# A change to a kernel

A Trainium2 kernel in raw Bass. Each change is traced through the code before it is run; then its result is given, and at the end why.

## The inputs

From the reference program:

~~~python
kernel_name = 'mk_seq_postln_d1_jaxref_r8_343fdb'
_drawn_inputs = setup_inputs
def setup_inputs(seed: int=0):
    np.random.seed(seed)
    _w = jnp.asarray
    def _L0_attn_setup():
        import jax, jax.numpy as jnp
        import numpy as np
        NUM_HEADS = 16
        HIDDEN = 128
        HEAD_DIM = HIDDEN // NUM_HEADS
        B, L = (2, 256)
        key = jax.random.key(seed)
        ks = jax.random.split(key, 5)
        scale = 1.0 / np.sqrt(HIDDEN)
        return {'x': jax.random.normal(ks[0], (B, L, HIDDEN), dtype=jnp.float32), 'Wq': jax.random.normal(ks[1], (HIDDEN, HIDDEN), dtype=jnp.float32) * scale, 'Wk': jax.random.normal(ks[2], (HIDDEN, HIDDEN), dtype=jnp.float32) * scale, 'Wv': jax.random.normal(ks[3], (HIDDEN, HIDDEN), dtype=jnp.float32) * scale, 'Wo': jax.random.normal(ks[4], (HIDDEN, HIDDEN), dtype=jnp.float32) * scale}
    _L0_attn_in = _L0_attn_setup()
    def _L0_ffn_setup():
        import jax, jax.numpy as jnp
        import numpy as np
        B, L, D = (2, 128, 128)
        HID, E, K = (256, 8, 2)
        key = jax.random.key(seed)
        ks = jax.random.split(key, 4)
        std = 0.02
        return {'x': jax.random.normal(ks[0], (B, L, D), dtype=jnp.float32), 'router_scale': jnp.ones((D,), dtype=jnp.float32), 'router_w': jax.random.normal(ks[1], (D, E), dtype=jnp.float32) * std, 'gating_w': jax.random.normal(ks[2], (E, 2, HID, D), dtype=jnp.float32) * std, 'linear_w': jax.random.normal(ks[3], (E, HID, D), dtype=jnp.float32) * std, 'per_expert_scale': jnp.ones((E,), dtype=jnp.float32)}
    _L0_ffn_in = _L0_ffn_setup()
    _d = {'L0_attn_x': _L0_attn_in['x'], 'L0_attn_Wq': _L0_attn_in['Wq'], 'L0_attn_Wk': _L0_attn_in['Wk'], 'L0_attn_Wv': _L0_attn_in['Wv'], 'L0_attn_Wo': _L0_attn_in['Wo'], 'L0_ffn_router_scale': _L0_ffn_in['router_scale'], 'L0_ffn_router_w': _L0_ffn_in['router_w'], 'L0_ffn_gating_w': _L0_ffn_in['gating_w'], 'L0_ffn_linear_w': _L0_ffn_in['linear_w'], 'L0_ffn_per_expert_scale': _L0_ffn_in['per_expert_scale']}
    _x0 = _d['L0_attn_x']
    _d['L0_attn_x'] = jax.random.normal(jax.random.fold_in(jax.random.key(seed), 1), (1, 2048, 128), dtype=_x0.dtype)
    del _x0
    return _d
def setup_inputs(seed=0):
    import zlib
    import numpy as np
    out = dict(_drawn_inputs(seed))
    spreads = {'L0_ffn_router_scale': (1.0, 0.6), 'L0_ffn_per_expert_scale': (1.0, 0.6)}
    factors = {'L0_attn_Wq': 3.459,
     'L0_ffn_router_w': 8.0,
     'L0_ffn_gating_w': 8.0,
     'L0_ffn_linear_w': 8.0}
    for name, (base, spread) in spreads.items():
        noise = np.random.default_rng([zlib.crc32(name.encode()), seed]).standard_normal(out[name].shape)
        drawn = base * np.exp(spread * noise) if base else spread * noise
        out[name] = jnp.asarray(drawn.astype(out[name].dtype))
    for name, factor in factors.items():
        out[name] = (out[name] * factor).astype(out[name].dtype)
    return out
~~~

## The kernel

This version passes the check below. Parts that the changes do not touch are left out, as marked.

~~~python
from contextlib import ExitStack
import concourse.bass as bass
from concourse import mybir
from concourse.alu_op_type import AluOpType as ALU
F32 = mybir.dt.float32
F32R = mybir.dt.float32r
I32 = mybir.dt.int32
U32 = mybir.dt.uint32
ACT = mybir.ActivationFunctionType
AX = mybir.AxisListType
P = 128
D = 128
T = 2048
CHUNKS = T // P
GROUP = 4
GROUPS = CHUNKS // GROUP
PAIR = 2
PAIRS = CHUNKS // PAIR
PE_PAIRS = (3, 5, 6, 7)
POOL_PAIRS = (1, 2, 4)
V_PAIR = PAIRS - 1
H, HD = 16, 8
HE = HD + 1
KV = H * HE * HD
HEADS = [(0, 6), (6, 12), (12, 16)]
E, K, HID = 8, 2, 256
HB = HID // P
REGION = T + P
SPARE = E * REGION
BUFS = 8
FULL = T * K // P
TILES = FULL + E - 1
ROUNDS, REST = divmod(TILES, BUFS)
NSPARE = TILES - FULL
PADS = E + NSPARE
ROW = D + 2
LN_EPS, RMS_EPS, DEN_MIN = 1e-5, 1e-6, 1e-6
BELOW = -3.0e38
CONST = {}
_at = 0
for _name, _n in (("tri", P), ("stri", P), ("ident", P), ("ones", P), ("block", H * HE), ("desc", GROUP * E),
                  ("tok", K * GROUP), ("ebase", E), ("tile", TILES), ("half", GROUP), ("pad", PADS)):
    CONST[_name] = (_at, _at + _n)
    _at += _n
NCONST = _at
class Steps:
    def __init__(self, eng, sem):
        self.eng, self.sem, self.base, self.n = eng, sem, 0, 0
    def start(self, base):
        self.base, self.n = base, 0
    def ready(self, last=0):
        self.eng.wait_ge(self.sem, self.base + self.n - last)
    def did(self, ins):
        ins.then_inc(self.sem, 1)
        self.n += 1
    def chain(self, ins):
        self.did(ins)
        self.ready()
def build(nc, xT, x, wqkv, wo, rw, rscale, pes, gate_w, lin_w, consts, out):
    zbuf = nc.dram_tensor("zbuf", (SPARE + NSPARE * P, ROW), F32, kind="Internal").ap()
    both = nc.dram_tensor("both", (K * T + PADS * P, D), F32, kind="Internal").ap()
    with ExitStack() as ctx:
        def sb(name, shape, dt=F32):
            return ctx.enter_context(nc.sbuf_tensor(name, shape, dt))
        def bank(name, shape):
            return ctx.enter_context(nc.psum_tensor(name, shape, F32))
        def sem(name):
            return ctx.enter_context(nc.semaphore(name))
        C = sb("C", [P, NCONST])
        def const(name):
            a, b = CONST[name]
            return C[:, a:b]
        w_qkv = sb("w_qkv", [P, 3 * D])
        w_o = sb("w_o", [P, D])
# ... lines 75 to 118 left out
        R = {n: sb("r_" + n, [P, GROUP, E]) for n in names}
# ... lines 120 to 139 left out
        skip = sb("skip", [P, E])
        past = sb("past", [1, TILES, E])
        pskip = sb("pskip", [1, TILES, E])
        te_f = sb("te_f", [1, TILES])
        tr_f = sb("tr_f", [1, TILES])
        tr_g = sb("tr_g", [1, TILES])
        te_g = sb("te_g", [1, TILES])
        tile_e = sb("tile_e", [1, TILES], I32)
        tile_r = sb("tile_r", [1, TILES], I32)
        zin = sb("zin", [P, BUFS, ROW])
        zin_hi = sb("zin_hi", [P, 2, P], F32R)
        zin_lo = sb("zin_lo", [P, 2, P], F32R)
        gelu = sb("gelu", [P, 2, HID])
        act = sb("act", [P, 2, HID])
        actT = sb("actT", [P, 2, HB, P])
        yout = sb("yout", [P, BUFS, D])
        zall = sb("zall", [P, CHUNKS, D])
        pl = sb("pl", [P, CHUNKS, K, D])
# ... lines 158 to 163 left out
        B = [bank(f"bank{i}", [P, 512]) for i in range(8)]
# ... lines 165 to 231 left out
        padded = sem("padded")
        zin_loaded = [sem(f"zin_loaded{j}") for j in range(BUFS)]
        zinTp_done = sem("zinTp_done")
        w_hi_done = sem("w_hi_done")
# ... lines 236 to 243 left out
        yp_done = sem("yp_done")
        yout_done = sem("yout_done")
        placed = [sem(f"placed{j}") for j in range(BUFS)]
        pl_loaded = [sem(f"pl_loaded{g}") for g in range(PAIRS)]
        s1_done = sem("s1_done")
# ... lines 249 to 257 left out
        res_v_done = sem("res_v_done")
        stored = sem("stored")
        pads_done = sem("pads_done")
        scatter_go = sem("scatter_go")
        dve_steps = sem("dve_steps")
        def is_last(g):
            return isinstance(g, int) and g == GROUPS - 1
        def has_own(g):
            return isinstance(g, int) and g == GROUPS - 2
        def rows_of(g):
            return rows2 if has_own(g) else rows
        def slot_of(g):
            return slot2 if has_own(g) else slot
        def wait_for_rows(eng, g):
            if not has_own(g):
                eng.wait_ge(scattered, 16 * (K * GROUP * (g - 1 if is_last(g) else g) + 1))
        def total_of(g):
            c = slice(PAIR * g, PAIR * g + PAIR)
            return sum_ps[g].rearrange("p (c d) -> p c d", d=D) if g in PE_PAIRS else s2[:, c, :]
        def exists(g, m):
            return not isinstance(g, int) or 0 <= GROUP * g + m < CHUNKS
        def groups(eng, step, start=lambda g: None):
            for m in range(-2, 2):
                step(0, m, None)
            for m in range(2, 6):
                step(0, m, None)
            with eng.Fori(1, GROUPS - 1) as g:
                start(g)
                for m in range(2, 6):
                    step(g, m, m - 2)
            start(GROUPS - 1)
            for m in range(2, 6):
                step(GROUPS - 1, m, m - 2)
        def at(k):
            return slice(k, k + 1) if isinstance(k, int) else bass.ds(k, 1)
        def after(eng, signal, count):
            if not (isinstance(count, int) and count <= 0):
                eng.wait_ge(signal, count)
        def tiles(eng, *stages):
            def step(k, n, rounds=0):
                for lag, stage in stages:
                    if not isinstance(k, int) or 0 <= k - lag < TILES:
                        stage(k - lag, (n - lag) % BUFS, rounds + (n - lag) // BUFS)
            for k in range(REST):
                step(k, k)
            with eng.Fori(0, ROUNDS) as i:
                for b in range(BUFS):
                    step(BUFS * i + (REST + b), REST + b, i)
            for k in range(TILES, TILES + max(lag for lag, _ in stages)):
                step(k, k)
        block = ctx.enter_context(nc.Block())
        @block.sync
        def _(sp):
            sp.dma_start(w_qkv[:, :], wqkv).then_inc(w_loaded, 16)
            for j in range(GROUP):
                sp.dma_start(xTs[:, j, :], xT[:, j * P:(j + 1) * P]).then_inc(xT_loaded[j], 16)
                if j == 0:
                    sp.dma_start(C[:, :], consts).then_inc(c_loaded, 16)
            sp.dma_start(w_o[:, :], wo).then_inc(wr_loaded, 16)
            sp.dma_start(w_rs[:, :], rscale).then_inc(z_saved, 16)
            sp.dma_start(pes_b[:, :], pes).then_inc(wr_loaded, 16)
            sp.dma_start(xs[:, :, :], x.rearrange("(c p) d -> p c d", p=P)).then_inc(x_loaded, 16)
            def save_z(g):
                if is_last(g):
                    sp.wait_ge(z_done, GROUP * g + GROUP // 2)
                    sp.wait_ge(v_z_done, GROUP // 2)
                else:
                    sp.wait_ge(z_done, GROUP * g + GROUP)
                sp.dma_start(zall[:, bass.ds(GROUP * g, GROUP), :], zs[:, :, :]).then_inc(z_saved, 16)
            def load(g):
                for j in range(GROUP):
                    n = GROUP * g + j
                    sp.wait_ge(qkv_done, n - GROUP + 1)
                    sp.dma_start(xTs[:, j, :], xT[:, bass.ds(n * P, P)]).then_inc(xT_loaded[j], 16)
                if not isinstance(g, int):
                    save_z(g - 2)
            load(1)
            for i in range(GROUP):
                e = slice(i * E // GROUP, (i + 1) * E // GROUP)
                sp.dma_start(w_g[:, e, :], gate_w.rearrange("p (e h) -> p e h", e=E)[:, e, :])\
                  .then_inc(wg_loaded[i], 16)
            sp.dma_start(w_l[:, :], lin_w).then_inc(wl_loaded, 16)
            with sp.Fori(2, GROUPS) as g:
                load(g)
            save_z(GROUPS - 2)
            save_z(GROUPS - 1)
            sp.wait_ge(cnt_done, 1)
            sp.wait_ge(pads_done, 1)
            end = sp.alloc_register("rows_end")
            for e in range(E):
                sp.reg_load(end, cnt_i[0:1, e:e + 1])
                at = sp.snap(end, min_val=0, max_val=SPARE - P)
                sp.dma_start(zbuf[bass.ds(at, P), :], pads[:, e, :]).then_inc(padded, 16)
            sp.dma_start(zbuf[SPARE:, :].rearrange("(b p) r -> p b r", p=P), pads[:, E:, :]).then_inc(padded, 16)
            sp.wait_ge(table_done, 1)
            first_rows = []
            for b in range(BUFS):
                row = sp.alloc_register(f"tile_row{b}")
                sp.reg_load(row, tile_r[0:1, b:b + 1])
                first_rows.append(sp.snap(row, min_val=0, max_val=SPARE + (NSPARE - 1) * P))
            sp.wait_ge(padded, 16 * (E + 1))
            sp.wait_ge(scattered, 16 * (K * (CHUNKS - GROUP) + 1))
            sp.wait_ge(scattered2, 16 * K * GROUP)
            for b in range(BUFS):
                sp.dma_start(zin[:, b, :], zbuf[bass.ds(first_rows[b], P), :]).then_inc(zin_loaded[b], 16)
            with sp.Fori(1, ROUNDS) as i:
                for b in range(BUFS):
                    k = BUFS * i + b
                    sp.reg_load(row, tile_r[0:1, bass.ds(k, 1)])
                    at = sp.snap(row, min_val=0, max_val=SPARE + (NSPARE - 1) * P)
                    sp.wait_ge(placed[b], 16 * i)
                    sp.dma_start(zin[:, b, :], zbuf[bass.ds(at, P), :]).then_inc(zin_loaded[b], 16)
            for k in range(BUFS * ROUNDS, TILES):
                b = k % BUFS
                sp.reg_load(row, tile_r[0:1, k:k + 1])
                at_row = sp.snap(row, min_val=0, max_val=SPARE + (NSPARE - 1) * P)
                sp.wait_ge(placed[b], 16 * ROUNDS)
                sp.dma_start(zin[:, b, :], zbuf[bass.ds(at_row, P), :]).then_inc(zin_loaded[b], 16)
            for b in range(BUFS):
                sp.wait_ge(placed[b], 16 * (ROUNDS + (b < REST)))
            for g in range(PAIRS):
                a = K * g * PAIR * P
                sp.dma_start(pl[:, g * PAIR:(g + 1) * PAIR, :, :].rearrange("p c k d -> p c (k d)"),
                             both[a:a + K * PAIR * P, :].rearrange("(c p k) d -> p c (k d)", p=P, k=K))\
                  .then_inc(pl_loaded[g], 16)
            for g in range(PAIRS):
                if g == V_PAIR:
                    sp.wait_ge(res_v_done, PAIR)
                else:
                    sp.wait_ge(res_done, PAIR * (g + 1))
                sp.dma_start(out[g * PAIR * P:(g + 1) * PAIR * P, :].rearrange("(c p) d -> p c d", p=P),
                             res[:, g * PAIR:(g + 1) * PAIR, :]).then_inc(stored, 16)
            sp.wait_ge(stored, 16 * PAIRS)
        @block.gpsimd
        def _(pool):
            pool.dma_start(w_r0[:, :], rw).then_inc(scattered, 16)
            pool.memset(v1[:, :, :], 1.0).then_inc(pool_set_up, 1)
            pool.memset(pads[:, :, :], 0.0).then_inc(pool_set_up, 1)
            pool.wait_ge(c_loaded, 16)
            pool.wait_ge(pool_set_up, 2)
            pool.tensor_copy(pads[:, :, D + 1].bitcast(I32), const("pad"))\
                .then_inc(pads_done, 1)
            def outer(g, m):
                n, s = GROUP * g + m, m % GROUP
                pool.wait_ge(phi_done, n + 1)
                after(pool, pre_done, 3 * (n - GROUP + 1))
                a = v1[:, s, :].rearrange("p (h e) -> p h e", e=HE).unsqueeze(3).to_broadcast([P, H, HE, HD])
                b = qk[:, s, D:2 * D].rearrange("p (h d) -> p h d", d=HD).unsqueeze(2).to_broadcast([P, H, HE, HD])
                pool.tensor_tensor(kv[:, s, :].rearrange("p (h e d) -> p h e d", e=HE, d=HD), a, b,
                                   ALU.mult).then_inc(kv_done, 1)
            def norm_pow(g):
                pool.wait_ge(vare_done, g + 1)
                pool.tensor_tensor(rstd[:, :], vare[:, :], const("half"), ALU.pow).then_inc(rstd_done, 1)
            def rms_pow(g):
                pool.wait_ge(zsqe_done, g + 1)
                pool.tensor_tensor(rrms[:, :], zsqe[:, :], const("half"), ALU.pow).then_inc(rrms_done, 1)
            def scatter(g, part=range(GROUP), of_rank=range(K)):
                pool.wait_ge(route_done, g + 1)
                for j in part:
                    pool.wait_ge(rows_done, GROUP * g + j + 1)
                    for r in of_rank:
                        c = r * GROUP + j
                        pool.indirect_dma_start(
                            zbuf, bass.IndirectOffsetOnAxis(ap=slot_of(g)[:, c:c + 1].bitcast(U32), axis=0),
                            rows_of(g)[:, j, r, :], None)\
                            .then_inc(scattered2 if has_own(g) else scattered, 16)
            def step(g, m, route):
                if route == 0:
                    if g >= 2:
                        scatter(g - 2, (0,))
                    norm_pow(g - 1)
                if route == 2:
                    rms_pow(g - 1)
                if exists(g, m + 2):
                    outer(g, m + 2)
                if route == 0 and g >= 2:
                    scatter(g - 2, (1,))
                if route == 2 and g >= 2:
                    scatter(g - 2, (2, 3))
            for m in range(-2, 2):
                step(0, m, None)
            for g in range(GROUPS):
                for m in range(2, 6):
                    step(g, m, m - 2 if g else None)
            last = GROUPS - 1
            norm_pow(last)
            scatter(last - 1, (0,), (0,))
            rms_pow(last)
            scatter(last - 1, (0,), (1,))
            scatter(last - 1, (1, 2, 3))
            scatter(last)
            def place(k, b):
                pool.wait_ge(yout_done, k + 1)
                pool.sem_inc(scatter_go, 1)
                pool.indirect_dma_start(
                    both, bass.IndirectOffsetOnAxis(ap=zin[:, b, D + 1:D + 2].bitcast(U32), axis=0),
                    yout[:, b, :], None).then_inc(placed[b], 16)
            with pool.Fori(0, ROUNDS) as i:
                for b in range(BUFS):
                    place(BUFS * i + b, b)
            for k in range(BUFS * ROUNDS, TILES):
                place(k, k % BUFS)
            def power(g):
                c = slice(PAIR * g, PAIR * g + PAIR)
                pool.wait_ge(fvar_done, g + 1)
                pool.tensor_tensor(frs[:, c], fvar[:, c], const("half")[:, 0:PAIR], ALU.pow).then_inc(frs_done, 1)
            def add(g):
                c = slice(PAIR * g, PAIR * g + PAIR)
                pool.wait_ge(pl_loaded[g], 16)
                pool.tensor_tensor(s1[:, c, :], pl[:, c, 0, :], pl[:, c, 1, :], ALU.add).then_inc(s1_done, 1)
            for g in range(PAIRS + 2):
                if g in POOL_PAIRS:
                    add(g)
                if g >= 2:
                    power(g - 2)
        @block.tensor
        def _(pe):
            def project(g, m):
                n = GROUP * g + m
                pe.wait_ge(xT_loaded[m % GROUP], 16 * (g + m // GROUP + 1))
                after(pe, act_in, 3 * n)
                pe.matmul(qkv_ps[:, 0:3 * D], xTs[:, m % GROUP, :], w_qkv[:, :], start=True, stop=True)\
                  .then_inc(qkv_done, 1)
            def prefix(g, m):
                n, s = GROUP * g + m, m % GROUP
                pe.wait_ge(phi_done, n + 1)
                after(pe, oT_done, n - 1)
                pe.transpose(qT_ps, qk[:, s, 0:D], const("ident")).then_inc(qTp_done, 1)
                pe.wait_ge(kv_done, n + 1)
                for b, (h0, h1) in enumerate(HEADS):
                    after(pe, pre_used, 3 * (n - 1) + b + 1 if not isinstance(g, int) or n else 0)
                    c0, c1 = h0 * HE * HD, h1 * HE * HD
                    pe.matmul(pre_ps[b][:, 0:c1 - c0], const("tri"), kv[:, s, c0:c1], start=True, stop=True)\
                      .then_inc(pre_done, 1)
            def state(g, m):
                n, s = GROUP * g + m, m % GROUP
                pe.wait_ge(state_used, n + 1)
                pe.matmul(state_ps, qk[:, s, D:2 * D], v1[:, s, :], start=False, stop=False,
                          skip_group_check=True).then_inc(state_done, 1)
                pe.wait_ge(qT_done, n + 1)
# ... lines 498 to 500 left out
            def turn_o(g, m):
                n = GROUP * g + m
                pe.wait_ge(o_done, n + 1)
                pe.wait_ge(qT_done, n + 2 if exists(g, m + 1) else CHUNKS)
                pe.transpose(oT_ps, o[:, m % 2, :], const("ident")).then_inc(oTp_done, 1)
            def put_out(g, m):
                n = GROUP * g + m
                after(pe, y_used, n)
                pe.matmul(y_ps, const("ident"), xs[:, at(n), :].rearrange("p c d -> p (c d)"),
                          start=True, stop=False)
                pe.wait_ge(oT_done, n + 1)
                pe.matmul(y_ps, oT[:, m % 2, :], w_o[:, :], start=False, stop=True).then_inc(y_done, 1)
            def turn_z(g):
                pe.wait_ge(z_done, GROUP * g + GROUP)
                for i in range(GROUP):
                    t = pe.transpose(turn_ps[:, i * P:(i + 1) * P], zs[:, i, :], const("ident"))
                t.then_inc(zTp_done, 1)
            def logits(g):
                pe.wait_ge(zT_done, g + 1)
                for i in range(GROUP):
                    t = pe.matmul(lg_ps[:, E * i:E * i + E], zT[:, i, :], w_r[:, :], start=True, stop=True)
                t.then_inc(lg_done, 1)
            def turn_last_z():
                pe.wait_ge(z_done, CHUNKS - GROUP // 2)
                for i in range(GROUP // 2):
                    t = pe.transpose(turn_ps[:, i * P:(i + 1) * P], zs[:, i, :], const("ident"))
                t.then_inc(zTp_done, 1)
                pe.wait_ge(v_z_done, GROUP // 2)
                pe.wait_ge(act_in, 3 * CHUNKS)
                for i in range(GROUP // 2, GROUP):
                    t = pe.transpose(qkv_ps[:, i * P:(i + 1) * P], zs[:, i, :], const("ident"))
                t.then_inc(zTp_done, 1)
            def last_logits():
                for i in range(GROUP):
                    if i % (GROUP // 2) == 0:
                        pe.wait_ge(zT_done, GROUPS + i // (GROUP // 2))
                    t = pe.matmul(lg_ps[:, E * i:E * i + E], zT[:, i, :], w_r[:, :], start=True, stop=True)
                t.then_inc(lg_done, 1)
            def ranks(g):
                pe.wait_ge(ind_done, g + 1)
                flat = R["ind"][:, :, :].rearrange("p c e -> p (c e)")
                n = GROUP * E
                pe.matmul(rank_ps[:, 0:n], const("stri"), flat, start=True, stop=True).then_inc(rank_done, 1)
                pe.matmul(rank_ps[:, n:2 * n], const("ones"), flat, start=True, stop=True).then_inc(rank_done, 1)
            def clear_state():
                pe.wait_ge(c_loaded, 16)
                pe.wait_ge(set_up, 1)
                pe.matmul(state_ps, zero[:, 0:P], zero[:, :], start=True, stop=False, skip_group_check=True)\
                  .then_inc(state_zero, 1)
            pe.wait_ge(w_loaded, 16)
            def step(g, m, route):
                if route == 2:
                    if exists(g, m - 1):
                        prefix(g, m - 1)
                    if exists(g, m + 2):
                        project(g, m + 2)
                    pe.wait_ge(qT_done, GROUP * g + m if exists(g, m - 1) else CHUNKS)
                    turn_z(g - 1)
                    if exists(g, m - 1):
                        state(g, m - 1)
                    pe.wait_ge(y_used, GROUP * g + m - 2 if exists(g, m - 3) else CHUNKS)
                    logits(g - 1)
                    if exists(g, m - 2):
                        turn_o(g, m - 2)
                        pe.wait_ge(lgs_done, g)
                        put_out(g, m - 2)
                    return
                first = isinstance(g, int) and g == 0 and m == 1
                if exists(g, m + 2) and not first:
                    project(g, m + 2)
                if isinstance(g, int) and g == 0 and m == -1:
                    clear_state()
                if exists(g, m - 1):
                    prefix(g, m - 1)
                if first:
                    project(g, m + 2)
                if exists(g, m - 2):
                    turn_o(g, m - 2)
                if route == 3 and exists(g, m - 1):
                    pe.wait_ge(inter_used, GROUP * g + m - 1)
                    ranks(g - 1)
                    pe.wait_ge(rank_used, g)
                if exists(g, m - 1):
                    state(g, m - 1)
                if exists(g, m - 2):
                    if isinstance(g, int) and g == 0 and m == 2:
                        pe.wait_ge(set_up, 3)
                        pe.wait_ge(wr_loaded, 32)
                        pe.wait_ge(x_loaded, 16)
                    put_out(g, m - 2)
                if route == 3 and not exists(g, m - 1):
                    ranks(g - 1)
            groups(pe, step)
            last = GROUPS - 1
            turn_last_z()
            last_logits()
            ranks(last)
            expert = [pe.alloc_register(f"expert{b}") for b in range(4)]
            def look_up(k, b):
                pe.reg_load(expert[b % 4], tile_e[0:1, at(k)])
            def expert_of(b):
                return pe.snap(expert[b % 4], min_val=0, max_val=E - 1)
            def turn_in(k, b, rnd):
                pe.wait_ge(zin_loaded[b], 16 * (rnd + 1))
                pe.transpose(zinT_ps[b % 2][:, 0:P], zin[:, b, 0:D], const("ident")).then_inc(zinTp_done, 1)
            def gates(k, b, rnd):
                e = expert_of(b)
                hi, lo = w_hi[:, bass.ds(e, 1), :], w_lo[:, bass.ds(e, 1), :]
                hi, lo = (w.rearrange("p e h -> p (e h)") for w in (hi, lo))
                pe.wait_ge(zin_lo_done, k + 1)
                g = gate_ps[b % 2][:, :]
                pe.matmul(g, zin_hi[:, b % 2, :], hi, start=True, stop=False)
                pe.matmul(g, zin_hi[:, b % 2, :], lo, start=False, stop=False)
                pe.matmul(g, zin_lo[:, b % 2, :], hi, start=False, stop=True).then_inc(gate_done, 1)
                if not isinstance(k, int) or k + 1 < TILES:
                    look_up(k + 1, b + 1)
            def output(k, b, rnd):
                e = expert_of(b)
                pe.wait_ge(actT_done, k + 1)
                for h in range(HB):
                    mm = pe.matmul(yout_ps[b % 2][:, 0:D], actT[:, b % 2, h, :],
                                   w_l[:, bass.ds(e * (HB * D) + h * D, D)], start=(h == 0), stop=(h == HB - 1))
                mm.then_inc(yp_done, 1)
            def turn_act(k, b, rnd):
                pe.wait_ge(act_done, k + 1)
                for h in range(HB):
                    mm = pe.transpose(actT_ps[b % 2][:, h * P:(h + 1) * P], act[:, b % 2, h * P:(h + 1) * P],
                                      const("ident"))
                mm.then_inc(actTp_done, 1)
            pe.wait_ge(w_lo_done, E)
            pe.wait_ge(wl_loaded, 16)
            pe.wait_ge(table_done, 1)
            pe.wait_ge(route_done, GROUPS)
            look_up(0, 0)
            tiles(pe, (0, turn_in), (1, gates), (3, output), (2, turn_act))
            pe.wait_ge(z_saved, 16 * (GROUPS + 1))
            pe.wait_ge(yout_done, TILES)
            for g in PE_PAIRS:
                c = slice(PAIR * g, PAIR * g + PAIR)
                pe.matmul(sum_ps[g], const("ident"), zall[:, c, :].rearrange("p c d -> p (c d)"),
                          start=True, stop=False)
            for g in PE_PAIRS:
                c = slice(PAIR * g, PAIR * g + PAIR)
                pe.wait_ge(pl_loaded[g], 16)
                pe.matmul(sum_ps[g], const("ident"), pl[:, c, 0, :], start=False, stop=False)
                pe.matmul(sum_ps[g], const("ident"), pl[:, c, 1, :], start=False, stop=True).then_inc(sum_done, 1)
        @block.scalar
        def _(ac):
            def inputs(g, m):
                n = GROUP * g + m
                ac.wait_ge(qkv_done, n + 1)
                after(ac, phi_done, n - 1)
                ac.activation(eqk[:, m % 2, :], qkv_ps[:, 0:2 * D], ACT.Exp).then_inc(act_in, 1)
                ac.activation(rqk[:, m % 2, :], qkv_ps[:, 0:2 * D], ACT.Relu).then_inc(act_in, 1)
                after(ac, state_done, n - GROUP + 1)
                after(ac, kv_done, n - GROUP + 1)
                ac.activation(v1[:, m % GROUP, :].rearrange("p (h e) -> p h e", e=HE)[:, :, 0:HD],
                              qkv_ps[:, 2 * D:3 * D].rearrange("p (h d) -> p h d", d=HD),
                              ACT.Copy).then_inc(act_in, 1)
            def copy_qT(g, m):
                n = GROUP * g + m
                ac.wait_ge(qTp_done, n + 1)
                after(ac, inter_done, n - 1)
                ac.copy(qT[:, m % 2, :], qT_ps).then_inc(qT_done, 1)
            def copy_oT(g, m):
                n = GROUP * g + m
                ac.wait_ge(oTp_done, n + 1)
                after(ac, y_done, n - 1)
                ac.copy(oT[:, m % 2, :], oT_ps).then_inc(oT_done, 1)
            def copy_y(g, m, aside):
                n, s = GROUP * g + m, m % GROUP
                ac.wait_ge(y_done, n + 1)
                after(ac, negm_done, g + m // GROUP)
                ac.activation(y[:, GROUP if aside else s, :], y_ps, ACT.Identity,
                              accum_out=ysum[:, s:s + 1]).then_inc(y_used, 1)
            def spread(g, chunks=range(GROUP)):
                ac.wait_ge(negm_done, g + 2 if is_last(g) and GROUP - 1 in chunks else g + 1)
                after(ac, y_moved, g)
                for i in chunks:
                    after(ac, ssq_done, GROUP * g + i)
                    ac.activation(junk[:, 0, :], y[:, i, :], ACT.Square, bias=negm[:, i:i + 1],
                                  accum_out=ssq[:, i:i + 1]).then_inc(ssq_done, 1)
            def normalise(g, chunks=range(GROUP)):
                ac.wait_ge(shift_done, g + 1)
                ac.wait_ge(rstd_done, g + 1)
                after(ac, rows_done, GROUP * g)
                ac.wait_ge(z_saved, 16 * (g + 1))
                for i in chunks:
                    ac.activation(zs[:, i, :], y[:, i, :], ACT.Identity, bias=shift[:, i:i + 1],
                                  scale=rstd[:, i:i + 1]).then_inc(z_done, 1)
            def move_y(g):
                ac.wait_ge(z_done, GROUP * g + GROUP)
                ac.wait_ge(y_used, GROUP * g + GROUP + 1)
                ac.copy(y[:, 0, :], y[:, GROUP, :]).then_inc(y_moved, 1)
            def squares(g, chunks=range(GROUP)):
                for i in chunks:
                    ac.wait_ge(z_done, GROUP * g + i + 1)
                    after(ac, zsq_done, GROUP * g + i)
                    ac.activation(junk[:, 1, :], zs[:, i, :], ACT.Square,
                                  accum_out=zsq[:, i:i + 1]).then_inc(zsq_done, 1)
            def copy_zT(g):
                ac.wait_ge(zTp_done, g + 1)
                ac.copy(zT[:, :, :].rearrange("p c t -> p (c t)"), turn_ps[:, :]).then_inc(zT_done, 1)
            def copy_last_zT():
                for half, turned in enumerate((turn_ps, qkv_ps)):
                    chunks = slice(half * GROUP // 2, (half + 1) * GROUP // 2)
                    ac.wait_ge(zTp_done, GROUPS + half)
                    ac.copy(zT[:, chunks, :].rearrange("p c t -> p (c t)"),
                            turned[:, chunks.start * P:chunks.stop * P]).then_inc(zT_done, 1)
            def copy_logits(g):
                ac.wait_ge(lg_done, g + 1)
                ac.copy(lgs[:, :, :].rearrange("p c e -> p (c e)"), lg_ps).then_inc(lgs_done, 1)
            def fill_rows(g):
                if is_last(g):
                    ac.wait_ge(v_z_done, GROUP // 2)
                wait_for_rows(ac, g)
                for i in range(GROUP):
                    ac.activation(rows_of(g)[:, i, :, 0:D], zs[:, i, :].unsqueeze(1).to_broadcast([P, K, D]),
                                  ACT.Copy).then_inc(rows_done, 1)
            def exp_logits(g):
                ac.wait_ge(dlog_done, g + 1)
                ac.activation(R["elog"][:, :, :], R["dlog"][:, :, :], ACT.Exp).then_inc(elog_done, 1)
            def split_weights(i):
                ac.wait_ge(wg_loaded[i], 16)
                for e in range(i * E // GROUP, (i + 1) * E // GROUP):
                    ac.copy(w_hi[:, e, :], w_g[:, e, :]).then_inc(w_hi_done, 1)
            ac.preload_act_table_set("exp_and_others")
            ac.wait_ge(pool_set_up, 1)
            def step(g, m, route):
                if route == 1:
                    if exists(g, m - 1):
                        copy_qT(g, m - 1)
                    if exists(g, m - 2):
                        copy_oT(g, m - 2)
                    normalise(g - 1)
                    if exists(g, m - 3):
                        move_y(g - 1)
                    if exists(g, m + 2):
                        inputs(g, m + 2)
                elif route == 2:
                    if exists(g, m - 1):
                        copy_qT(g, m - 1)
                    squares(g - 1)
                    copy_zT(g - 1)
                    if exists(g, m + 2):
                        inputs(g, m + 2)
                    copy_logits(g - 1)
                    if exists(g, m - 2):
                        copy_oT(g, m - 2)
                else:
                    if exists(g, m + 2):
                        inputs(g, m + 2)
                    if exists(g, m - 1):
                        copy_qT(g, m - 1)
                    if exists(g, m - 2):
                        copy_oT(g, m - 2)
                if route == 0:
                    spread(g - 1)
                if route == 3 and is_last(g):
                    spread(g, (2,))
                if exists(g, m - 2):
                    copy_y(g, m - 2, route == 0)
                if route == 2:
                    if is_last(g):
                        fill_rows(g - 1)
                    exp_logits(g - 1)
                    if is_last(g):
                        spread(g, (0, 1))
                if route == 3:
                    if is_last(g):
                        spread(g, (3,))
                    else:
                        fill_rows(g - 1)
                if isinstance(g, int) and g == 0 and m >= 2:
                    split_weights(m - 2)
            groups(ac, step)
            last = GROUPS - 1
            ahead = range(GROUP // 2)
# ... lines 779 to 784 left out
            fill_rows(last)
            def split_zin(k, b, rnd):
                ac.wait_ge(zinTp_done, k + 1)
                ac.copy(zin_hi[:, b % 2, :], zinT_ps[b % 2][:, 0:P]).then_inc(zin_hi_done, 1)
            def gelu_gate(k, b, rnd):
                ac.wait_ge(gate_done, k + 1)
                ac.activation(gelu[:, b % 2, :], gate_ps[b % 2][:, 0:HID], ACT.Gelu_apprx_tanh).then_inc(gelu_done, 1)
            def copy_actT(k, b, rnd):
                ac.wait_ge(actTp_done, k + 1)
                ac.copy(actT[:, b % 2, :, :].rearrange("p h t -> p (h t)"), actT_ps[b % 2][:, 0:HID])\
                  .then_inc(actT_done, 1)
            tiles(ac, (0, split_zin), (1, gelu_gate), (2, copy_actT))
            for g in range(V_PAIR):
                ac.wait_ge(fshift_done, g + 1)
# ... lines 799 to 804 left out
        def _(ve):
# ... lines 806 to 815 left out
            def heads(t, n=H):
                return t.rearrange("p (h e) -> p h e", e=HE)
            def features(g, m):
                n, s = GROUP * g + m, m % GROUP
                ve.wait_ge(act_in, 3 * (n + 1))
                after(ve, state_done, n - GROUP + 1)
                after(ve, kv_done, n - GROUP + 1)
                ve.scalar_tensor_tensor(out=qk[:, s, :], in0=eqk[:, m % 2, :], scalar=1.0, in1=rqk[:, m % 2, :],
                                        op0=ALU.min, op1=ALU.add).then_inc(phi_done, 1)
            def mask_state(g, m):
                n = GROUP * g + m
                if isinstance(g, int) and n < 1:
                    ve.wait_ge(state_zero, 1)
                else:
                    ve.wait_ge(state_done, n)
                after(ve, inter_done, n - 1)
                ve.tensor_tensor(state_m[:, m % 2, :], state_ps, const("block"), ALU.mult).then_inc(state_used, 1)
            def attend(g, m, between):
# ... lines 834 to 861 left out
                ve.wait_ge(inter_used, n + 1)
                ve.tensor_scalar(den[:, :], heads(num2[:, :])[:, :, HD], DEN_MIN, None, ALU.max).then_inc(den_done, 1)
                between(6)
                ve.wait_ge(den_done, n + 1)
# ... lines 866 to 872 left out
            def by_token(t):
                return t.unsqueeze(2).to_broadcast([P, GROUP, E])
            def by_rank(t):
                return t.unsqueeze(1).to_broadcast([P, K, GROUP, E])
            def tt(out, a, b, op, last=0):
                st.ready(last)
                st.did(ve.tensor_tensor(out, a, b, op))
            def ts(out, a, s1, s2, op0, op1=None, last=0):
                st.ready(last)
                st.did(ve.tensor_scalar(out, a, s1, s2, op0) if op1 is None else
                       ve.tensor_scalar(out, a, s1, s2, op0, op1))
            def reduce(out, a, op, last=0):
                st.ready(last)
                st.did(ve.tensor_reduce(out, a, AX.X, op))
            def inverse(out, a, last=0):
                st.ready(last)
                st.did(ve.reciprocal(out, a))
            def copy(out, a, last=0):
                st.ready(last)
                st.did(ve.tensor_copy(out, a))
            desc = const("desc").rearrange("p (c e) -> p c e", e=E)
            A = {n: t[:, :, :] for n, t in R.items()} | {n: t[:, :] for n, t in R1.items()}
            rank_of, tot_of = rank[:, 0], rank[:, 1]
            def mean(g, a, b):
                ve.wait_ge(y_used, GROUP * g + b)
                ve.tensor_scalar(negm[:, a:b], ysum[:, a:b], -1.0 / D, None, ALU.mult).then_inc(negm_done, 1)
# ... lines 899 to 909 left out
            def choose(g, i):
# ... lines 911 to 921 left out
                if i == 4:
                    reduce(A["m1"], A["logit"], ALU.max)
                    tt(A["eq1"], A["logit"], by_token(A["m1"]), ALU.is_equal)
                if i == 5:
                    tt(A["key1"], A["eq1"], desc, ALU.mult)
                    reduce(A["k1"], A["key1"], ALU.max)
                if i == 6:
                    tt(A["ind1"], desc, by_token(A["k1"]), ALU.is_equal)
# ... lines 930 to 933 left out
                if i == 7:
                    reduce(A["m2"], A["rest"], ALU.max)
                    tt(A["eq2"], A["rest"], by_token(A["m2"]), ALU.is_equal)
                if i == 8:
                    tt(A["key2"], A["eq2"], desc, ALU.mult)
                    reduce(A["k2"], A["key2"], ALU.max)
                    tt(A["ind2"], desc, by_token(A["k2"]), ALU.is_equal)
                    st.ready()
# ... lines 942 to 987 left out
            def normalise_behind():
                ve.wait_ge(shift_done, GROUPS)
                ve.wait_ge(rows_done, CHUNKS - GROUP)
                ve.wait_ge(z_saved, 16 * GROUPS)
                for i in behind:
                    ve.tensor_scalar(zs[:, i, :], y[:, i, :], rstd[:, i:i + 1], shift[:, i:i + 1], ALU.mult,
                                     ALU.add).then_inc(v_z_done, 1)
            def squares_behind():
                for i in behind:
                    ve.wait_ge(v_z_done, i - GROUP // 2 + 1)
                    if i > GROUP // 2:
                        ve.wait_ge(v_zsq_done, i - GROUP // 2)
                    ve.scalar_tensor_tensor(out=junk[:, 0, :], in0=zs[:, i, :], scalar=1.0, in1=zs[:, i, :],
                                            op0=ALU.mult, op1=ALU.mult,
                                            accum_out=zsq[:, i:i + 1]).then_inc(v_zsq_done, 1)
            parts = (mean_and_variance, lambda g, i: None, choose, weigh_and_place)
            def step(g, m, route):
                def between(i):
                    if route == 2 and i == 5 and is_last(g):
                        mean(g, 0, GROUP - 1)
                    if route is not None:
                        parts[route](g - 1, i)
                if route == 0 and (not isinstance(g, int) or g > 1):
                    ve.wait_ge(route_done, g - 1)
                if exists(g, m - 1):
                    attend(g, m - 1, between)
                else:
                    if exists(g, m + 2):
                        features(g, m + 2)
                    if isinstance(g, int) and g == 0 and m == 0:
                        mask_state(0, 0)
                    for i in range(9):
                        if route == 3 and i == 2:
                            mean(g, GROUP - 1, GROUP)
                        if route == 3 and i == 5:
                            mean_and_variance(g, 4)
                        if route == 3 and i == 8:
                            mean_and_variance(g, 8)
                            normalise_behind()
                        between(i)
            ROUTE_STEPS = 12 + 21
            groups(ve, step, lambda g: st.start(lead + ROUTE_STEPS * (g - 1)))
            assert st.n == ROUTE_STEPS, st.n
            last = GROUPS - 1
# ... lines 1032 to 1043 left out
            st.chain(ve.tensor_scalar(nt_s[:, :], nt_i[:, :], P.bit_length() - 1, None, ALU.arith_shift_right))
            st.chain(ve.tensor_copy(ntile[:, :], nt_s[:, :]))
            cum = ntile
            for by, nxt in ((1, cumA), (2, cumB), (4, cumC)):
                st.did(ve.tensor_copy(nxt[:, 0:by], cum[:, 0:by]))
                st.chain(ve.tensor_tensor(nxt[:, by:E], cum[:, by:E], cum[:, 0:E - by], ALU.add))
                cum = nxt
            st.chain(ve.tensor_scalar(skip[:, :], ntile[:, :], float(-P), float(REGION), ALU.mult, ALU.add))
            a, b = CONST["tile"]
            num_t = C[0:1, a:b]
            tt(past[:, :, :], cum[0:1, :].unsqueeze(1).to_broadcast([1, TILES, E]),
               num_t.unsqueeze(2).to_broadcast([1, TILES, E]), ALU.is_le)
            st.ready()
            tt(pskip[:, :, :], past[:, :, :], skip[0:1, :].unsqueeze(1).to_broadcast([1, TILES, E]), ALU.mult)
            st.ready()
            st.chain(ve.tensor_reduce(te_f[:, :], past[:, :, :], AX.X, ALU.add))
            st.chain(ve.tensor_reduce(tr_f[:, :], pskip[:, :, :], AX.X, ALU.add))
            st.chain(ve.tensor_scalar(te_g[:, :], te_f[:, :], float(E - 1), None, ALU.min))
            st.chain(ve.tensor_copy(tile_e[:, :], te_g[:, :]))
            st.chain(ve.scalar_tensor_tensor(out=tr_g[:, :], in0=num_t, scalar=float(P), in1=tr_f[:, :],
                                             op0=ALU.mult, op1=ALU.add))
            ve.tensor_copy(tile_r[:, :], tr_g[:, :]).then_inc(table_done, 1)
            ve.wait_ge(table_done, 1)
            ve.wait_ge(w_hi_done, E)
            for e in range(E):
                ve.tensor_tensor(w_lo[:, e, :], w_g[:, e, :], w_hi[:, e, :].bitcast(F32),
                                 ALU.subtract).then_inc(w_lo_done, 1)
            def rest_zin(k, b, rnd):
                ve.wait_ge(zin_hi_done, k + 1)
                ve.tensor_tensor(zin_lo[:, b % 2, :], zinT_ps[b % 2][:, 0:P], zin_hi[:, b % 2, :].bitcast(F32),
                                 ALU.subtract).then_inc(zin_lo_done, 1)
            def activate(k, b, rnd):
                ve.wait_ge(gelu_done, k + 1)
                ve.scalar_tensor_tensor(out=act[:, b % 2, :], in0=gelu[:, b % 2, :], scalar=zin[:, b, D:D + 1],
                                        in1=gate_ps[b % 2][:, HID:2 * HID], op0=ALU.mult, op1=ALU.mult)\
                  .then_inc(act_done, 1)
            def take(k, b, rnd):
                ve.wait_ge(yp_done, k + 1)
                ve.tensor_copy(yout[:, b, :], yout_ps[b % 2][:, 0:D]).then_inc(yout_done, 1)
            tiles(ve, (0, rest_zin), (3, take), (1, activate))
            ve.wait_ge(z_saved, 16 * (GROUPS + 1))
            def total(g):
                c = slice(PAIR * g, PAIR * g + PAIR)
                if g in POOL_PAIRS:
                    ve.wait_ge(s1_done, POOL_PAIRS.index(g) + 1)
                else:
                    ve.wait_ge(pl_loaded[g], 16)
                    ve.tensor_tensor(s1[:, c, :], pl[:, c, 0, :], pl[:, c, 1, :], ALU.add).then_inc(s1v_done, 1)
                    ve.wait_ge(s1v_done, sum(h not in PE_PAIRS + POOL_PAIRS for h in range(g + 1)))
                ve.tensor_tensor(s2[:, c, :], s1[:, c, :], zall[:, c, :], ALU.add).then_inc(s2_done, 1)
            def statistics(g):
                if g in PE_PAIRS:
                    ve.wait_ge(sum_done, PE_PAIRS.index(g) + 1)
                else:
                    ve.wait_ge(s2_done, sum(h not in PE_PAIRS for h in range(g + 1)))
                for j in range(PAIR):
                    ve.bn_stats(fstat[:, PAIR * g + j, :], total_of(g)[:, j, :]).then_inc(fstat_done, 1)
            def aggregate(g):
                ve.wait_ge(fstat_done, PAIR * (g + 1))
                for i in range(PAIR * g, PAIR * g + PAIR):
                    ve.bn_aggr(fmv[:, i, :], fstat[:, i, :]).then_inc(fmv_done, 1)
            def variances(g):
                c = slice(PAIR * g, PAIR * g + PAIR)
                ve.wait_ge(fmv_done, PAIR * (g + 1))
                ve.tensor_scalar(fvar[:, c], fmv[:, c, 1], LN_EPS, None, ALU.add).then_inc(fvar_done, 1)
            def shifts(g):
                c = slice(PAIR * g, PAIR * g + PAIR)
                ve.wait_ge(frs_done, g + 1)
                ve.scalar_tensor_tensor(out=fshift[:, c], in0=fmv[:, c, 0], scalar=-1.0, in1=frs[:, c],
                                        op0=ALU.mult, op1=ALU.mult).then_inc(fshift_done, 1)
            for g in range(PAIRS + 2):
                if g < PAIRS and g not in PE_PAIRS:
                    total(g)
                if 1 <= g <= PAIRS:
                    aggregate(g - 1)
                if g < PAIRS:
                    statistics(g)
                if 1 <= g <= PAIRS:
                    variances(g - 1)
# ... lines 1123 to 1129 left out
def constants():
    import numpy as np
    c = np.zeros((P, NCONST), np.float32)
    i = np.arange(P)
    def put(name, v):
        a, b = CONST[name]
        c[:, a:b] = v
# ... lines 1137 to 1141 left out
    put("desc", np.tile(E - np.arange(E), GROUP)[None, :])
    put("tok", K * i[:, None] + (np.arange(K)[:, None] + K * P * np.arange(GROUP)[None, :]).reshape(1, -1))
    put("ebase", (np.arange(E) * REGION)[None, :])
    put("tile", np.arange(TILES)[None, :])
    put("half", -0.5)
    put("pad", K * T + i[:, None] + P * np.arange(PADS)[None, :])
    return c
def kernel(**inputs):
    import numpy as np
    import concourse.bacc as bacc
    from concourse.bass_utils import run_bass_kernel_spmd
    a = {k: np.asarray(v) for k, v in inputs.items()}
# ... lines 1154 to 1169 left out
    args = [nc.dram_tensor("in_" + k, v.shape, F32, kind="ExternalInput").ap() for k, v in arrays.items()]
    out = nc.dram_tensor("out_0", (T, D), F32, kind="ExternalOutput").ap()
    build(nc, *args, out)
    r = run_bass_kernel_spmd(nc, [{"in_" + k: v for k, v in arrays.items()}], core_ids=[0])
    return r.results[0]["out_0"].reshape(1, T, D)
~~~

## The check

Each version is built for the chip and then run in the instruction-level simulator with its race detector on. The run must end, and the outputs must be finite and agree with the reference within bounds. A version can fail by a data race, a semaphore race, a deadlock, NaN or inf, wrong values, a read of memory that it has not written, or a refusal by the build. The simulator fills memory that was never written with NaN and refuses most reads of bytes that still belong to an earlier tile. The race detector takes semaphore waits and drains, with what follows from them, as order. Queue order serves between TensorE's matmuls and transposes, except in the row-tile case below; on another engine it does not order a compute instruction's write after an earlier compute instruction's read, whatever the distance. It also counts as data races, when nothing orders them, two engines on one PSUM bank and 32-partition quadrant, reads included; two matmuls from different row tiles of one tiling mode into one bank and quadrant; and two Pool instructions in which different Q7 cores both read or both write the same 16 partitions, the cores being counted from each operand's start partition. A wait on an engine's compute instruction covers its earlier compute instructions. Most reads of SBUF or PSUM bytes last written under another tensor's name are refused, padding included.

## Change 1, to the kernel above

~~~diff
--- before.py
+++ after.py
@@ -294,17 +294,12 @@
             if not (isinstance(count, int) and count <= 0):
                 eng.wait_ge(signal, count)
         def tiles(eng, *stages):
-            def step(k, n, rounds=0):
+            def step(k):
                 for lag, stage in stages:
-                    if not isinstance(k, int) or 0 <= k - lag < TILES:
-                        stage(k - lag, (n - lag) % BUFS, rounds + (n - lag) // BUFS)
-            for k in range(REST):
-                step(k, k)
-            with eng.Fori(0, ROUNDS) as i:
-                for b in range(BUFS):
-                    step(BUFS * i + (REST + b), REST + b, i)
-            for k in range(TILES, TILES + max(lag for lag, _ in stages)):
-                step(k, k)
+                    if 0 <= k - lag < TILES:
+                        stage(k - lag, (k - lag) % BUFS, (k - lag) // BUFS)
+            for k in range(TILES + max(lag for lag, _ in stages)):
+                step(k)
         block = ctx.enter_context(nc.Block())
         @block.sync
         def _(sp):
@@ -360,18 +355,11 @@
             sp.wait_ge(scattered2, 16 * K * GROUP)
             for b in range(BUFS):
                 sp.dma_start(zin[:, b, :], zbuf[bass.ds(first_rows[b], P), :]).then_inc(zin_loaded[b], 16)
-            with sp.Fori(1, ROUNDS) as i:
-                for b in range(BUFS):
-                    k = BUFS * i + b
-                    sp.reg_load(row, tile_r[0:1, bass.ds(k, 1)])
-                    at = sp.snap(row, min_val=0, max_val=SPARE + (NSPARE - 1) * P)
-                    sp.wait_ge(placed[b], 16 * i)
-                    sp.dma_start(zin[:, b, :], zbuf[bass.ds(at, P), :]).then_inc(zin_loaded[b], 16)
-            for k in range(BUFS * ROUNDS, TILES):
-                b = k % BUFS
+            for k in range(BUFS, TILES):
+                rnd, b = divmod(k, BUFS)
                 sp.reg_load(row, tile_r[0:1, k:k + 1])
                 at_row = sp.snap(row, min_val=0, max_val=SPARE + (NSPARE - 1) * P)
-                sp.wait_ge(placed[b], 16 * ROUNDS)
+                sp.wait_ge(placed[b], 16 * rnd)
                 sp.dma_start(zin[:, b, :], zbuf[bass.ds(at_row, P), :]).then_inc(zin_loaded[b], 16)
             for b in range(BUFS):
                 sp.wait_ge(placed[b], 16 * (ROUNDS + (b < REST)))
@@ -452,10 +440,7 @@
                 pool.indirect_dma_start(
                     both, bass.IndirectOffsetOnAxis(ap=zin[:, b, D + 1:D + 2].bitcast(U32), axis=0),
                     yout[:, b, :], None).then_inc(placed[b], 16)
-            with pool.Fori(0, ROUNDS) as i:
-                for b in range(BUFS):
-                    place(BUFS * i + b, b)
-            for k in range(BUFS * ROUNDS, TILES):
+            for k in range(TILES):
                 place(k, k % BUFS)
             def power(g):
                 c = slice(PAIR * g, PAIR * g + PAIR)
@@ -595,11 +580,11 @@
             turn_last_z()
             last_logits()
             ranks(last)
-            expert = [pe.alloc_register(f"expert{b}") for b in range(4)]
+            expert = [pe.alloc_register(f"expert{b}") for b in range(BUFS)]
             def look_up(k, b):
-                pe.reg_load(expert[b % 4], tile_e[0:1, at(k)])
+                pe.reg_load(expert[b % BUFS], tile_e[0:1, k:k + 1])
             def expert_of(b):
-                return pe.snap(expert[b % 4], min_val=0, max_val=E - 1)
+                return pe.snap(expert[b % BUFS], min_val=0, max_val=E - 1)
             def turn_in(k, b, rnd):
                 pe.wait_ge(zin_loaded[b], 16 * (rnd + 1))
                 pe.transpose(zinT_ps[b % 2][:, 0:P], zin[:, b, 0:D], const("ident")).then_inc(zinTp_done, 1)
@@ -612,7 +597,7 @@
                 pe.matmul(g, zin_hi[:, b % 2, :], hi, start=True, stop=False)
                 pe.matmul(g, zin_hi[:, b % 2, :], lo, start=False, stop=False)
                 pe.matmul(g, zin_lo[:, b % 2, :], hi, start=False, stop=True).then_inc(gate_done, 1)
-                if not isinstance(k, int) or k + 1 < TILES:
+                if k + 1 < TILES:
                     look_up(k + 1, b + 1)
             def output(k, b, rnd):
                 e = expert_of(b)
@@ -632,7 +617,7 @@
             pe.wait_ge(table_done, 1)
             pe.wait_ge(route_done, GROUPS)
             look_up(0, 0)
-            tiles(pe, (0, turn_in), (1, gates), (3, output), (2, turn_act))
+            tiles(pe, (0, turn_in), (1, gates), (4, output), (2, turn_act))
             pe.wait_ge(z_saved, 16 * (GROUPS + 1))
             pe.wait_ge(yout_done, TILES)
             for g in PE_PAIRS:
@@ -1080,7 +1065,7 @@
             def take(k, b, rnd):
                 ve.wait_ge(yp_done, k + 1)
                 ve.tensor_copy(yout[:, b, :], yout_ps[b % 2][:, 0:D]).then_inc(yout_done, 1)
-            tiles(ve, (0, rest_zin), (3, take), (1, activate))
+            tiles(ve, (0, rest_zin), (4, take), (1, activate))
             ve.wait_ge(z_saved, 16 * (GROUPS + 1))
             def total(g):
                 c = slice(PAIR * g, PAIR * g + PAIR)
~~~

### Trace

1. The hunks in order.
- `tiles`: the runtime loop over rounds becomes a full unroll, with `k` from 0 to TILES + max lag − 1. It touches slot `b` and round `rnd` in every stage.
- SP: the `zin` reloads are unrolled for k = 8..38. Touches `zin`, `placed[b]`, `zin_loaded[b]`, `tile_r`.
- Pool: `place` is unrolled over k = 0..38. Touches `yout`, `zin`, `placed`, `both`.
- PE registers: 4 `expert` registers become 8, indexed `b % BUFS`; `look_up` uses a static slice of `tile_e`.
- PE: the guard in `gates` becomes `k + 1 < TILES`.
- PE stages: `output` moves from lag 3 to lag 4. Touches `actT`, `yout_ps`, `yp_done`.
- DVE stages: `take` moves from lag 3 to lag 4. Touches `yout_ps`, `yout`, `yout_done`.

2. Constants: FULL = 2048·2/128 = 32, TILES = 32 + 7 = 39, ROUNDS = 4, REST = 7. In `tiles`, tile 0 gets slot 0, round 0; tile 8 gets slot 0, round 1; tile 38 gets slot 6, round 4. PE runs steps 0..42, DVE 0..42 and ACT 0..40. Every stage meets each tile once, in rising order. The tuple order is the order inside a step.

3. SP reloads. Tile 8: rnd 1, b 0, `wait_ge(placed[0], 16)`. Tile 38: rnd 4, b 6, `wait_ge(placed[6], 64)`. Slot 6 has seen tiles 6, 14, 22 and 30 by then, which is four increments of 16. PE waits `16 * (rnd + 1)` = 80 for tile 38, and slot 6 gets five loads. The closing wait `16 * (ROUNDS + (b < REST))` is 80 for slots 0..6 and 64 for slot 7, which again matches. Only one DMA per slot semaphore is in flight, so each threshold has one meaning.

4. Does `place` or the reload overwrite something still read? `place(k)` waits `yout_done, k + 1`, and `take(k)` follows `activate(k)` on DVE, which read `zin[:, b, D:D + 1]`. The wait covers both. `take(k)` overwrites `yout[:, b]` of tile k−8. The load of tile k waited for that tile's `placed`, and `take(k)` descends from that load through `turn_in`, so it is ordered.

5. Registers. `output(k)` runs at PE step k+4, after `gates(k+3)`, which calls `look_up(k + 4, ...)`. With 4 registers that would clobber tile k's expert. With 8, indices k and k+4 differ, for example 0 and 4. The call with b = 7 passes 8, and 8 % 8 = 0. Tile 38 makes no look-up, so `tile_e[0:1, 39:40]` is never formed. This closes.

6. Deadlock? DVE step s is `rest_zin(s)`, `take(s-4)`, `activate(s-1)`. `take(s-4)` needs `output(s-4)` at PE step s. Before it, PE needs `gates(s-1)`, which waits for `rest_zin(s-1)`, and `turn_act(s-3)`, which waits for `activate(s-3)`. Both lie in earlier DVE steps. `turn_in(s)` needs a load behind `place(s-8)`, hence `take(s-8)` at DVE step s−4. No cycle appears.

7. `actT` with two slots and the longer lag: can `copy_actT(k)` overwrite tile k−2 before `output(k-2)` has read it? `copy_actT(k)` waits `actTp_done, k + 1`, set by `turn_act(k)` at PE step k+2. In that step `output(k-2)` comes first in the tuple order. A wait on an engine's compute instruction covers its earlier compute instructions, so this closes. `turn_act(k)` into `actT_ps[k % 2]` needs `copy_actT(k-2)` finished; `output(k-2)`, just ahead, waits `actT_done, k - 1`. That closes too.

8. `act`: `activate(k)` overwrites what `turn_act(k-2)` read. It waits `gelu_done, k + 1`, which rests on `gates(k)` at PE step k+1, after `turn_act(k-2)` at step k. Closed. `gate_ps`: `gates(k)` waits `zin_lo_done, k + 1`, from `rest_zin(k)` at DVE step k, after `activate(k-2)` at step k−1; `activate(k-2)` itself waited for the gelu reader. `zinT_ps`: `turn_in(k)` follows `gates(k-2)`, which waited for `rest_zin(k-2)`. Closed.

9. `yout_ps[b % 2]`: `output(k)` overwrites the bank read by `take(k-2)`. `output` has no wait on `yout_done`; its own wait is `pe.wait_ge(actT_done, k + 1)`. That chain runs `copy_actT(k)`, `turn_act(k)`, `activate(k)` at DVE step k+1. In the old schedule `take(k-2)` sat in that same DVE step ahead of `activate(k)`, so the chain covered it for every tile. With lag 4, `take(k-2)` is in step k+2, behind `activate(k)`, and the chain reaches only `take(k-3)`.

10. Does another PE wait make up for it? In the middle, k = 20: PE step 24 runs `gates(23)` before `output(20)`, waiting for `rest_zin(23)` at DVE step 23. `take(18)` is at DVE step 22, so it is covered. PE step 23 also ran `turn_act(21)`, which waited for `activate(21)` at DVE step 22, after `take(18)`. Two independent covers exist here, both from later tiles.

11. The last tiles, where later tiles run out:
- `output(36)`, PE step 40: `gates(39)` does not exist. `turn_act(37)` at step 39 waited for `activate(37)` at DVE step 38, behind `take(34)`. Covered.
- `output(37)`, step 41: `turn_act(38)` at step 40 waited for `activate(38)` at DVE step 39, behind `take(35)`. Covered.
- `output(38)`, step 42: `turn_act(39)` does not exist, nor do `gates(41)` or `turn_in(42)`. The only new wait is `actT_done` ≥ 39, and its chain ends at `activate(38)`, DVE step 39, behind `take(35)`. `take(36)` is at DVE step 40.

12. Do tiles 36 and 38 share the bank? Slots 4 and 6 both give index 0 of `yout_ps`, so yes. Could ACT carry the missing order? Its tail, `copy_actT(37)` and `copy_actT(38)`, waits on `actTp_done` only, which comes from PE. Pool and SP are not waited on by PE in this tail. The wait `pe.wait_ge(yout_done, TILES)` comes after `tiles` and so after `output(38)`. Nothing orders DVE's read of `yout_ps[0]` in `take(36)` before PE's write in `output(38)`.

13. The Trainium skill's PSUM page says a TensorE write and a VectorE read in one bank and quadrant at once are not arbitrated and raise a collision, so a semaphore guard is required. The bank assignment of `yout_ps` is left out, but the same list entry is used by both accesses, so the finding does not depend on it.

14. Weighing. Slots, rounds, registers and `actT` hold, and no cycle was found. The one fault is the unguarded reuse of `yout_ps[0]` by the last tile. The order is absent on every schedule, even if `take(36)` usually finishes first, so the race detector should report PE's matmul of tile 38 against DVE's copy of tile 36. The forecast is a data race.

Verdict before the run: it fails with a data race (chance of passing: 5 in 100).

### Result

The version failed with a data race.

~~~text
PsumBankConflict: PSUM bank conflict (core 0): PE WRITE(bank6) and the earlier DVE READ(bank6) both use PSUM bank 6, partitions 0-31, and nothing orders them: the earlier instruction is DVE instruction #476 and engine PE is only synchronized with DVE instructions through #475.
Prior Instruction I-4571 : DVE TensorCopy wait:S[yp_done]>=37 out=[dt.float32@yout_set+512:[[1024, 128], [1, 128]]] in=[dt.float32@bank6_set:[[512, 128], [1, 128]]]  update:S[yout_done]++1
Current Instruction I-2881 :  PE Matmult out=[dt.float32@bank6_set:[[512, 128], [1, 128]]] in=[dt.float32@w_l_set:R[PE_tmp_2879][[2048, 128], [1, 128]], dt.float32@actT_set:[[512, 128], [1, 128]]] start_tensor_calc=True stop_tensor_calc=False tile_size=(128, 128) tile_position=(0, 0) 
~~~

## Why change 1 failed

Another version passed the same check. Against the failing version:

~~~diff
--- before.py
+++ after.py
@@ -602,6 +602,8 @@
             def output(k, b, rnd):
                 e = expert_of(b)
                 pe.wait_ge(actT_done, k + 1)
+                if k >= 2:
+                    pe.wait_ge(yout_done, k - 1)
                 for h in range(HB):
                     mm = pe.matmul(yout_ps[b % 2][:, 0:D], actT[:, b % 2, h, :],
                                    w_l[:, bass.ds(e * (HB * D) + h * D, D)], start=(h == 0), stop=(h == HB - 1))
~~~

The pair named is `take(36)`, the copy that waits `yp_done` >= 37, and the first matmul of `output(38)`. Slots 4 and 6 both select `yout_ps[0]`, printed as bank 6.

`output` waits only on `actT_done`, so reuse of its bank is ordered through `copy_actT(k)`, `turn_act(k)` and `activate(k)`. `activate(k)` is in DVE step k+1. With `(3, take)` that step ran `take(k-2)` just before it, and this protected every tile in the passing kernel. With `(4, take)` it runs `take(k-3)`, so for tile 38 the chain ends behind `take(35)`. The message agrees: PE is synchronized through #475 and the reader is #476.

Earlier tiles are covered by waits of later tiles, such as `turn_act(k+1)` in the preceding PE step. For tile 38 there is no tile 39.

The added `pe.wait_ge(yout_done, k - 1)` asks for 37 at k = 38, the increment of `take(36)`. It cures the fault and makes no cycle: `take(k-2)` waits for `output(k-2)`, and it and the DVE work queued ahead of it need no PE work later than step k+2, while `output(k)` is in step k+4.

The deciding rule comes from the message and the PSUM page of the Trainium skill: a TensorE write and a VectorE read in one bank and quadrant need a semaphore. The chip does not arbitrate; an overlap raises `PSUM_COLLISION` and mostly gives the reader wrong data. Whether they overlap on a chip was not run.

The trace in hindsight. Step 9 found the lost cover and step 11 decided the case: `output(38)`'s wait reaches `activate(38)` in DVE step 39, while `take(36)` is in step 40. Tiles 36 and 37 are indeed covered by `turn_act(37)` and `turn_act(38)`, and the message's `yp_done` >= 37 is the named reader.

Step 13 met the left-out bank map without needing it; the message supplies bank 6. The passing version, which adds only the wait, settles in the simulator the closed questions on slots, registers and `actT`. No second fault was named.

To carry over. When one stage of a software pipeline gets a longer lag, recheck each double-buffered PSUM bank whose reuse is ordered only through another stage's place in the same step, and do it for the final tile, where the waits of later tiles no longer exist.
